# A change to a kernel

A Trainium2 kernel in raw Bass. Each change is traced through the code before it is run; then its result is given, and at the end why.

## The inputs

The reference program's inputs, by name, type and shape:

~~~text
L0_attn_x: float32 [16, 256, 128]
L0_attn_w_qkv: float32 [384, 128]
L0_attn_b_qkv: float32 [384]
L0_attn_w_proj: float32 [128, 128]
L0_attn_b_proj: float32 [128]
L0_attn_pos_independent: float32 [32, 2]
L0_ffn_Wqkv: float32 [6, 128, 3072]
L0_ffn_q_scale: float32 [6, 64]
L0_ffn_k_scale: float32 [6, 64]
L0_ffn_Wo: float32 [6, 1024, 128]
L0_ffn_ln_g: float32 [6, 128]
L0_ffn_ln_b: float32 [6, 128]
L0_ffn_W1: float32 [6, 128, 682]
L0_ffn_b1: float32 [6, 682]
L0_ffn_W2: float32 [6, 341, 128]
L0_ffn_b2: float32 [6, 128]
~~~

## The kernel

This version passes the check below. Parts that the changes do not touch are left out, as marked.

~~~python
from contextlib import ExitStack
import concourse.bass as bass
import numpy as np
from concourse import mybir
F32 = mybir.dt.float32
BF16 = mybir.dt.bfloat16
ALU = mybir.AluOpType
ACT = mybir.ActivationFunctionType
AX = mybir.AxisListType.X
P = 128
B, T, D = 16, 256, 128
TQ = T // P
H = 16
HD0 = D // H
STRIP = 32
HPC0 = P // STRIP
NC0 = H // HPC0
HD = 64
HPC = P // HD
NCH = H // HPC
L = 6
WIN = 32
FI = 341
FC = 3
WO_AT = {1: (0, 4), 2: (4, 5), 3: (5, 6), 4: (6, 8)}
KB = P + WIN
S0W = 3 * P
EPS = 1e-5
MASKED = -1e30
NORM_GUARD = 1e-24
SWAP = [(r + 16) % 32 for r in range(32)]
ORDER = [16 * a + r if r < 16 else HD // 2 + 16 * a + r - 16 for a in range(2) for r in range(32)]
C_ID, C_CAUSAL, C_LOCAL, C_COS, C_SIN, C_BLK, C_ONE, C_POS = 0, 128, 512, 832, 1344, 1856, 1984, 1985
C_N = C_POS + 2 * P
A_Q, A_K, A_V, A_P, A_N = 0, 512, 1024, 1152, 1280
V_BQ, V_BK, V_BV, V_BP, V_POS, V_N = 0, 4, 8, 9, 10, 11
WCH = 3 * P
WA_N = NCH * WCH + 4
F_O, F_1, F_2, F_V = 0, 1024, 1792, 2176
F_G, F_B, F_B1, F_B2 = F_V, F_V + 1, F_V + 2, F_V + 8
WF_N = F_V + 9
def sequence_kernel(nc, x, consts, toeplitz, hope_w, hope_v, attn_w, ffn_w, out):
    with ExitStack() as ctx:
        def sb(name, shape, dt=F32):
            return ctx.enter_context(nc.sbuf_tensor(name, shape, dt))
        def sem(name):
            return ctx.enter_context(nc.semaphore(name))
        stream = sb("stream", [P, B * T])
        skip = sb("skip", [P, B * T])
        cst = sb("cst", [P, C_N])
        toep = sb("toep", [P, 8 * S0W])
        hw = sb("hw", [P, A_N])
        hv = sb("hv", [P, V_N])
        wa = sb("wa", [P, WA_N])
        wf = sb("wf", [P, WF_N])
        identb = sb("identb", [P, P], BF16)
        causalb = sb("causalb", [P, S0W], BF16)
        localb = sb("localb", [P, 2 * KB], BF16)
        mean_w = sb("mean_w", [P, P])
        eps = sb("eps", [P, 1])
        hbias = sb("hbias", [P, 8])
        qh = sb("qh", [P, NC0, T])
        kh = sb("kh", [P, NC0, T])
        v0 = sb("v0", [P, TQ, H, HD0 + 1])
        nmax0 = sb("nmax0", [P, H, TQ])
        prob0 = sb("prob0", [P, 2, S0W])
        pt0 = sb("pt0", [P, 2, S0W])
        rec0 = sb("rec0", [P, TQ * H])
        ao0 = sb("ao0", [P, TQ, D])
        aot0 = sb("aot0", [P, T])
        dev = sb("dev", [P, T])
        dsq = sb("dsq", [P, T])
        logv = sb("logv", [P, T])
        rstd = sb("rstd", [P, T])
        xn = sb("xn", [P, T])
        xs = sb("xs", [P, T])
        cosw = sb("cosw", [P, 2 * T])
        sinw = sb("sinw", [P, 2 * T])
        sq = sb("sq", [P, 2 * T])
# ... lines 80 to 98 left out
        xm = sb("xm", [P, T])
        xs2 = sb("xs2", [P, T])
        fval = sb("fval", [P, FC, T])
        fgate = sb("fgate", [P, FC, T])
        fact = sb("fact", [P, FC, T])
        fh = sb("fh", [P, FC, T])
        total = sb("total", [P, 4, T * B // 4])
        def bank(name):
            return ctx.enter_context(nc.psum_tensor(name, [P, 512], F32))
        QK0, QK1, NV, S0, S1, TT, OO, FF = [bank(n) for n in ("QK0", "QK1", "NV", "S0", "S1", "TT", "OO", "FF")]
# ... lines 109 to 117 left out
        t0_done = sem("t0_done")
# ... lines 119 to 122 left out
        v_done = sem("v_done")
# ... lines 124 to 128 left out
        y_done = sem("y_done")
        fmean_done = sem("fmean_done")
        fvar_done = sem("fvar_done")
        w1_done = sem("w1_done")
        w2_done = sem("w2_done")
# ... lines 134 to 137 left out
        ln_ready = sem("ln_ready")
        k0_ready = sem("k0_ready")
        v0_ready = sem("v0_ready")
        max0_ready = sem("max0_ready")
        pt0_ready = sem("pt0_ready")
        rec0_ready = sem("rec0_ready")
        ao0_ready = sem("ao0_ready")
        x1_ready = sem("x1_ready")
        tables_ready = sem("tables_ready")
        xs_ready = sem("xs_ready")
        v_ready = sem("v_ready")
        qkc_ready = sem("qkc_ready")
        qkx_ready = sem("qkx_ready")
# ... lines 151 to 156 left out
        xm_ready = sem("xm_ready")
# ... lines 158 to 160 left out
        fxn_ready = sem("fxn_ready")
        fval_ready = sem("fval_ready")
        fh_ready = sem("fh_ready")
        xnew_ready = sem("xnew_ready")
# ... lines 165 to 180 left out
        fgate_ready = sem("fgate_ready")
        fact_ready = sem("fact_ready")
        qks_ready = sem("qks_ready")
        qkr_ready = sem("qkr_ready")
        kr_ready = sem("kr_ready")
        consts_in = sem("consts_in")
        hope_in = sem("hope_in")
        x_in = sem("x_in")
        wa_in = sem("wa_in")
        wf_in = sem("wf_in")
        out_in = sem("out_in")
        FIRST = 1
        block = ctx.enter_context(nc.Block())
        def slot(t, n):
            return t[:, bass.ds(n * T, T)]
        def present(p, lag, k0, k1):
            return k0 if p >= lag else k1
        def pipeline(eng, step, before_layer=None):
            with eng.Fori(0, L) as l:
                if before_layer:
                    before_layer(l)
                n0 = l * B
                for p in range(NCH):
                    step(n0, n0, 0, p, True, False, False)
                for p in range(NCH):
                    step(n0, n0 + 1, 1, p, True, True, False)
                with eng.Fori(2, B) as s:
                    for p in range(NCH):
                        step(n0, n0 + s, s, p, True, True, True)
                for p in range(NCH):
                    step(n0, n0 + B, B, p, False, True, True)
                step(n0, n0 + B + 1, B + 1, 0, False, False, True)
        @block.sync
        def _(sp):
            sp.dma_start(cst[:, :], consts).then_inc(consts_in, 16)
            sp.dma_start(hw[:, :], hope_w).then_inc(hope_in, 16)
            sp.dma_start(hv[:, :], hope_v).then_inc(hope_in, 16)
            sp.dma_start(toep[:, :], toeplitz).then_inc(hope_in, 16)
            for g in range(4):
                nb_ = B // 4
                sp.dma_start(stream[:, g * nb_ * T:(g + 1) * nb_ * T].rearrange("p (b t) -> p b t", t=T),
                             x[g * nb_:(g + 1) * nb_].rearrange("b p t -> p b t")).then_inc(x_in, 16)
            for l in range(L):
                sp.wait_ge(v_done, l * (B * NCH) + FIRST)
                sp.wait_ge(tables_ready, l + FIRST)
                sp.dma_start(wa[:, :], attn_w[l]).then_inc(wa_in, 16)
                sp.wait_ge(xnew_ready, l * B + FIRST)
                sp.dma_start(wf[:, :], ffn_w[l]).then_inc(wf_in, 16)
            for g in range(4):
                sp.wait_ge(total_ready, g + 1 + FIRST)
                sp.dma_start(out[g * 4:(g + 1) * 4].rearrange("b p t -> p b t"),
                             total[:, g, :].rearrange("p (b t) -> p b t", t=T)).then_inc(out_in, 16)
            sp.wait_ge(out_in, 64)
        @block.tensor
        def _(pe):
# ... lines 236 to 240 left out
            def norm_sums(src, k, b):
                pe.wait_ge(log_ready, b * 2 + k + FIRST)
                mm(FF[:, 0:T], mean_w[:, :], src, start=True, stop=True).then_inc(mean_done, 1)
                pe.wait_ge(dsq_ready, b * 2 + k + 1 + FIRST)
                mm(FF[:, 0:T], mean_w[:, :], dsq[:, :], start=True, stop=True).then_inc(var_done, 1)
# ... lines 246 to 255 left out
            with pe.Fori(0, B) as b:
# ... lines 257 to 320 left out
                mm(FF[:, 0:T], hw[:, A_P:A_P + P], aot0[:, :], start=True, stop=True).then_inc(y0_done, 1)
                pe.wait_ge(x1_ready, b + 1 + FIRST)
                norm_sums(slot(skip, b), 1, b)
            def step(n0, n, s, p, k0, k1, k2):
                G = n * NCH + p
                if p == 0 and k0 and not k1:
                    pe.wait_ge(wa_in, n0 + 16)
                if k0:
                    w, qk = p * WCH, (QK0, QK1)[p % 2]
                    if p == 0:
                        pe.wait_ge(xs_ready, n + 1 + FIRST)
                    pe.wait_ge(sq_ready, G - 1 + FIRST)
                    for i in range(2):
                        last = mm(qk[:, i * T:(i + 1) * T], wa[:, w + i * P:w + (i + 1) * P], xs[:, :],
                                  start=True, stop=True)
                    last.then_inc(qk_done, 1)
                    pe.wait_ge(guard_ready, G + FIRST)
                    for t in range(TQ):
                        last = mm(NV[:, t * P:(t + 1) * P], xs[:, t * P:(t + 1) * P],
                                  wa[:, w + 2 * P:w + 3 * P], start=True, stop=True)
                    last.then_inc(v_done, 1)
                if k2 and p == 0:
                    pe.wait_ge(fh_ready, n - 1 + FIRST)
                    for j in range(FC):
                        last = mm(FF[:, 0:T], wf[:, F_2 + j * P:F_2 + (j + 1) * P], fh[:, j, :],
                                  start=(j == 0), stop=(j == FC - 1))
                    last.then_inc(w2_done, 1)
                if k1:
                    if p == 1:
                        pe.wait_ge(wf_in, n0 + 16)
                        pe.wait_ge(xnew_ready, n - 1 + FIRST)
                    if p in WO_AT:
                        c0, c1 = WO_AT[p]
# ... lines 354 to 369 left out
                if k1 and p == 5:
                    pe.wait_ge(fdsq_ready, n + FIRST)
                    mm(FF[:, 0:T], mean_w[:, :], dsq[:, :], start=True, stop=True).then_inc(fvar_done, 1)
                if k1 and p == 6:
                    up(n, 1)
                if present(p, 2, k0, k1):
                    par = p % 2
                    pe.wait_ge(p_ready, G - 2 + FIRST)
# ... lines 378 to 399 left out
                        last = mm(o[:, i, :], pt[:, par, i * P:(i + 1) * P], vs[:, q4, 0, i, :],
                                  start=False, stop=(i == HPC - 1))
                    last.then_inc(pv_done, 1)
                if k0:
                    pe.wait_ge(sq_ready, G + 1 + FIRST)
                    pe.wait_ge(v_ready, G + 1 + FIRST)
                    mm(NV[:, 0:T], blk, sq[:, T:2 * T], start=True, stop=True)
                    for t in range(TQ):
# ... lines 408 to 420 left out
                    pe.wait_ge(xs2_ready, n + FIRST)
                    mm(FF[:, 0:T], mean_w[:, :], xs2[:, :], start=True, stop=True).then_inc(fmean_done, 1)
                if k1 and p == 5:
                    up(n, 0)
                if k1 and p == 6:
                    up(n, 2)
            def up(n, j):
                pe.wait_ge(fxn_ready, n + FIRST)
                if j:
                    pe.wait_ge(fval_ready, (n - 1) * FC + j + FIRST)
                for i in range(2):
                    w = F_1 + (2 * j + i) * P
                    last = mm(FF[:, i * T:(i + 1) * T], wf[:, w:w + P], xn[:, :], start=True, stop=True)
                last.then_inc(w1_done, 1)
            pipeline(pe, step)
        @block.vector
        def _(dve):
            v = nc.vector
            for own in (setup_ready, casts_ready, hbias_ready, dev_ready, ln_ready, k0_ready, v0_ready,
                        max0_ready, pt0_ready, rec0_ready, ao0_ready, x1_ready, tables_ready, xs_ready, v_ready,
                        qkc_ready, qkx_ready, guard_ready, max_ready, nb_ready, ptp_ready, rec_ready, ao_ready,
                        xm_ready, xs2_ready, fdev_ready, fnorm_ready, fxn_ready, fval_ready, fh_ready,
                        xnew_ready, total_ready):
# ... lines 444 to 446 left out
            v.memset(v0[:, :, :, :], 1.0)
            v.memset(vs[:, :, :, :, :], 1.0)
            v.memset(vp[:, :, :, :], 1.0)
            v.memset(xs[:, :], 0.0)
            v.memset(xs2[:, :], 0.0).then_inc(setup_ready, 1)
            dve.wait_ge(setup_ready, 1 + FIRST)
            dve.wait_ge(consts_in, 16)
# ... lines 454 to 463 left out
            def norm(src, dst, k, b):
                dve.wait_ge(mean_done, b * 2 + k + 1 + FIRST)
                dve.wait_ge(ln_ready, b * 2 + k + FIRST)
                v.tensor_tensor(dev[:, :], src, FF[:, 0:T], ALU.subtract).then_inc(dev_ready, 1)
                dve.wait_ge(rstd_ready, b * 2 + k + 1 + FIRST)
                v.tensor_tensor(dst, dev[:, :], rstd[:, :], ALU.mult).then_inc(ln_ready, 1)
# ... lines 470 to 506 left out
                v.scalar_tensor_tensor(slot(skip, b), FF[:, 0:T], hv[:, V_BP:V_BP + 1], slot(stream, b),
                                       ALU.add, ALU.add).then_inc(x1_ready, 1)
                norm(slot(skip, b), slot(stream, b), 1, b)
            def before_layer(l):
                dve.wait_ge(wa_in, l * 16 + 16)
                sc = NCH * WCH
                dve.wait_ge(qks_ready, l * (B * NCH) + FIRST)
                for i in range(2):
                    v.tensor_scalar(cosw[:, i * T:(i + 1) * T], cst[:, C_COS + i * T:C_COS + (i + 1) * T],
                                    wa[:, sc + 2 * i:sc + 2 * i + 1], None, ALU.mult)
                for i in range(2):
                    last = v.tensor_scalar(sinw[:, i * T:(i + 1) * T], cst[:, C_SIN + i * T:C_SIN + (i + 1) * T],
                                           wa[:, sc + 2 * i + 1:sc + 2 * i + 2], None, ALU.mult)
                last.then_inc(tables_ready, 1)
                dve.wait_ge(tables_ready, l + 1 + FIRST)
            def step(n0, n, s, p, k0, k1, k2):
                G = n * NCH + p
                if k0 and p == 0:
                    dve.wait_ge(v_done, G + FIRST)
                    dve.wait_ge(xnew_ready, n0 + FIRST)
                    src = slot(stream, s)
                    v.tensor_copy(xs[0:HD, :], src[0:HD, :])
                    v.tensor_copy(xs[HD:P, 1:T], src[HD:P, 0:T - 1]).then_inc(xs_ready, 1)
                if present(p, 1, k0, k1):
                    dve.wait_ge(n_done, G + FIRST)
                    dve.wait_ge(log2_ready, G - 1 + FIRST)
                    v.tensor_scalar(ng[:, :], NV[:, 0:T + 4], NORM_GUARD, None, ALU.max).then_inc(guard_ready, 1)
                if k1 and p == 5:
                    dve.wait_ge(fmean_done, n + FIRST)
                    v.tensor_tensor(dev[:, :], xs2[:, :], FF[:, 0:T], ALU.subtract).then_inc(fdev_ready, 1)
                if k1 and p == 6:
                    value(n, 0)
                if k1 and p == 7:
                    value(n, 2)
                if k0:
                    dve.wait_ge(qk_done, G + 1 + FIRST)
                    if p >= 2 or k1:
# ... lines 544 to 549 left out
                    if present(p, 5, k0, k1):
                        dve.wait_ge(pv_done, G - 4 + FIRST)
                    v.transpose(ptp[:, (p - 3) % 2, :, :], pb[0:WIN, (p - 3) % 2, :, 0:WIN]).then_inc(ptp_ready, 1)
                if k2 and p == 0:
                    dve.wait_ge(w2_done, n - 1 + FIRST)
                    v.scalar_tensor_tensor(slot(stream, s - 2), FF[:, 0:T], wf[:, F_B2:F_B2 + 1], xm[:, :],
                                           ALU.add, ALU.add).then_inc(xnew_ready, 1)
                if k0:
                    dve.wait_ge(v_done, G + 1 + FIRST)
                    nv = NV[:, 0:T].rearrange("p (t i e) -> p t i e", t=TQ, i=HPC)
                    v.tensor_copy(vs[:, p % 4, :, :, 0:HD], nv)
                    v.tensor_copy(vp[:, p % 4, :, 0:HD], nv[P - WIN:P, 0, :, :]).then_inc(v_ready, 1)
                if k1 and p == 4:
                    dve.wait_ge(y_done, n + FIRST)
                    dve.wait_ge(xnew_ready, n - 1 + FIRST)
                    v.tensor_tensor(xm[:, :], FF[:, 0:T], slot(stream, s - 1), ALU.add).then_inc(xm_ready, 1)
                    dve.wait_ge(xm_ready, n + FIRST)
                    v.tensor_copy(xs2[0:HD, :], xm[0:HD, :])
                    v.tensor_copy(xs2[HD:P, 1:T], xm[HD:P, 0:T - 1]).then_inc(xs2_ready, 1)
                if k1 and p == 5:
                    dve.wait_ge(frstd_ready, n + FIRST)
                    v.scalar_tensor_tensor(dev[:, :], dev[:, :], wf[:, F_G:F_G + 1], rstd[:, :], ALU.mult, ALU.mult)\
                        .then_inc(fnorm_ready, 1)
                    dve.wait_ge(fnorm_ready, n + FIRST)
                    v.tensor_scalar(xn[:, :], dev[:, :], wf[:, F_B:F_B + 1], None, ALU.add)\
                        .then_inc(fxn_ready, 1)
                if k1 and p == 6:
                    value(n, 1)
                if present(p, 2, k0, k1):
                    par = p % 2
                    dve.wait_ge(s_done, G - 1 + FIRST)
# ... lines 581 to 601 left out
                    v.tensor_tensor(ao[:, (p - 3) % 2, :, :].rearrange("p t (i e) -> p (t i) e", e=HD), o[:, :, 0:HD],
                                    rec[:, :].unsqueeze(2).to_broadcast([P, 4, HD]), ALU.mult)\
                        .then_inc(ao_ready, 1)
                if k1 and p == 7:
                    dve.wait_ge(fact_ready, n + FIRST)
                    dve.wait_ge(fval_ready, n * FC + FIRST)
                    v.tensor_tensor(fh[:, :, :], fval[:, :, :], fact[:, :, :], ALU.mult).then_inc(fh_ready, 1)
            def value(n, j):
                dve.wait_ge(fgate_ready, (n - 1) * FC + j + 1 + FIRST)
                v.tensor_scalar(fval[:, j, :], FF[:, 0:T], wf[:, F_B1 + 2 * j:F_B1 + 2 * j + 1], None, ALU.add)\
                    .then_inc(fval_ready, 1)
            dve.wait_ge(ln_ready, 2 * B + FIRST)
            pipeline(dve, step, before_layer)
            dve.wait_ge(xnew_ready, L * B + FIRST)
            for g in range(4):
                w = B * T // 4
                v.tensor_tensor(total[:, g, :], stream[:, g * w:(g + 1) * w], skip[:, g * w:(g + 1) * w], ALU.add)\
                    .then_inc(total_ready, 1)
        @block.scalar
        def _(act):
# ... lines 622 to 629 left out
            def norm(k, b):
                act.wait_ge(dev_ready, b * 2 + k + 1 + FIRST)
                a(dsq[:, :], dev[:, :], ACT.Square).then_inc(dsq_ready, 1)
                act.wait_ge(var_done, b * 2 + k + 1 + FIRST)
                a(logv[:, :], FF[:, 0:T], ACT.Ln, bias=eps[:, 0:1]).then_inc(log_ready, 1)
                act.wait_ge(log_ready, b * 2 + k + 1 + FIRST)
                a(rstd[:, :], logv[:, :], ACT.Exp, scale=-0.5).then_inc(rstd_ready, 1)
# ... lines 637 to 652 left out
                act.wait_ge(aot0_done, b + 1 + FIRST)
                a(aot0[:, :], NV[:, 0:T], ACT.Identity, bias=hv[:, V_BV:V_BV + 1]).then_inc(aot0_ready, 1)
                norm(1, b)
            def step(n0, n, s, p, k0, k1, k2):
                G = n * NCH + p
                if present(p, 1, k0, k1):
                    act.wait_ge(guard_ready, G + FIRST)
                    act.wait_ge(rn_ready, G - 1 + FIRST)
                    a(lg[:, :], ng[:, :], ACT.Ln).then_inc(log2_ready, 1)
                    act.wait_ge(log2_ready, G + FIRST)
                    if present(p, 3, k0, k1):
                        act.wait_ge(kr_ready, G - 2 + FIRST)
                        act.wait_ge(p_ready, G - 2 + FIRST)
                    a(rn[:, (p - 1) % 2, :], lg[:, :], ACT.Exp, scale=-0.5).then_inc(rn_ready, 1)
                if k1 and p == 5:
                    act.wait_ge(fdev_ready, n + FIRST)
                    a(dsq[:, :], dev[:, :], ACT.Square).then_inc(fdsq_ready, 1)
                if k1 and p == 6:
                    gate(n, 0)
                if k1 and p == 7:
                    gate(n, 2)
                if present(p, 3, k0, k1):
                    act.wait_ge(t_done, G - 2 + FIRST)
                    if present(p, 5, k0, k1):
                        act.wait_ge(pv_done, G - 4 + FIRST)
                    a(pt[:, (p - 3) % 2, :], TT[:, :], ACT.Copy).then_inc(pt_ready, 1)
                if k0:
                    act.wait_ge(qkx_ready, G + 1 + FIRST)
                    act.wait_ge(n_done, G + FIRST)
                    a(sq[:, :], (QK0, QK1)[p % 2][:, :], ACT.Square).then_inc(sq_ready, 1)
                if k1 and p == 5:
                    act.wait_ge(fvar_done, n + FIRST)
                    a(logv[:, :], FF[:, 0:T], ACT.Ln, bias=eps[:, 0:1]).then_inc(flog_ready, 1)
                    act.wait_ge(flog_ready, n + FIRST)
                    a(rstd[:, :], logv[:, :], ACT.Exp, scale=-0.5).then_inc(frstd_ready, 1)
                if k1 and p == 6:
                    gate(n, 1)
                if k1 and p == 7:
                    act.wait_ge(fgate_ready, n * FC + FIRST)
                    a(fact[:, :, :], fgate[:, :, :], ACT.Gelu).then_inc(fact_ready, 1)
                    nc.scalar.preload_act_table_set("natural_log_exp_and_others")
                if present(p, 2, k0, k1):
                    par = p % 2
                    act.wait_ge(nb_ready, G - 1 + FIRST)
                    if present(p, 4, k0, k1):
                        act.wait_ge(t_done, G - 3 + FIRST)
                        act.wait_ge(ptp_ready, G - 3 + FIRST)
                    for i, sc in enumerate((S0, S1)):
                        k, r = TQ * i, T + i
                        a(pa[:, par, i, :], sc[:, 0:P], ACT.Exp, bias=nb[:, par, k:k + 1],
                          scale=rn[:, par, r:r + 1])
                        k, r = k + 1, r + HPC
                        last = a(pb[:, par, i, :], sc[:, KB:2 * KB], ACT.Exp, bias=nb[:, par, k:k + 1],
                                 scale=rn[:, par, r:r + 1])
                    last.then_inc(p_ready, 1)
                if present(p, 4, k0, k1):
                    c = (p - 4) % NCH
                    act.wait_ge(aot_done, G - 3 + FIRST)
                    if c == 0 and k1:
                        act.wait_ge(y_done, n + FIRST)
                    a(aot[:, c, :], TT[:, 0:T], ACT.Copy).then_inc(aot_ready, 1)
            def gate(n, j):
                act.wait_ge(w1_done, (n - 1) * FC + j + 1 + FIRST)
                b1 = F_B1 + 2 * j + 1
                a(fgate[:, j, :], FF[:, T:2 * T], ACT.Identity, bias=wf[:, b1:b1 + 1]).then_inc(fgate_ready, 1)
            pipeline(act, step)
        @block.gpsimd
        def _(pool):
            g = nc.gpsimd
            for own in (qks_ready, qkr_ready, kr_ready):
                pool.sem_inc(own, FIRST)
            def step(n0, n, s, p, k0, k1, k2):
                G = n * NCH + p
                if present(p, 1, k0, k1):
                    par = (p - 1) % 2
                    pool.wait_ge(qkr_ready, G + FIRST)
                    pool.wait_ge(rn_ready, G + FIRST)
                    if present(p, 3, k0, k1):
                        pool.wait_ge(s_done, G - 2 + FIRST)
                    g.tensor_tensor(kr[:, par, :], qkr[:, par, T:2 * T], rn[:, par, 0:T], ALU.mult)\
                        .then_inc(kr_ready, 1)
                if k0:
                    par = p % 2
                    pool.wait_ge(qkx_ready, G + 1 + FIRST)
                    g.tensor_tensor(qks[:, par, :], qkx[:, par, :], sinw[:, :], ALU.mult).then_inc(qks_ready, 1)
                    pool.wait_ge(qks_ready, G + 1 + FIRST)
                    if p >= 2 or k1:
                        pool.wait_ge(s_done, G - 1 + FIRST)
                    g.tensor_tensor(qkr[:, par, :], qkc[:, par, :], qks[:, par, :], ALU.add).then_inc(qkr_ready, 1)
            pipeline(pool, step)
def constants():
    c = np.zeros((P, C_N), np.float32)
    c[:, C_ID:C_ID + P] = np.eye(P, dtype=np.float32)
# ... lines 746 to 764 left out
    for k, sc in enumerate((8.0 * scale, 1.0 / scale)):
        at = C_COS + k * T
        c[:, at:at + T] = np.tile((cos * sc).T[ORDER], (2, 1))
        at = C_SIN + k * T
        c[:, at:at + T] = np.tile((sin * sign * sc).T[ORDER], (2, 1))
# ... lines 770 to 788 left out
def kernel(**inputs):
# ... lines 790 to 799 left out
    for at, bt, k in ((A_Q, V_BQ, 0), (A_K, V_BK, 1)):
# ... lines 801 to 814 left out
    attn_w = np.zeros((L, P, WA_N), f)
    parts = np.stack([w[:, :, 0][..., order], w[:, :, 1][..., order], w[:, :, 2]], 3)
    attn_w[:, :, :NCH * WCH] = parts.reshape(L, D, NCH * WCH)
    for i, (nm, at) in enumerate((("q", order), ("q", partner), ("k", order), ("k", partner))):
        sc = g[f"L0_ffn_{nm}_scale"][:, at]
        attn_w[:, :HD, NCH * WCH + i] = sc
        attn_w[:, HD:, NCH * WCH + i] = sc
    ffn_w = np.zeros((L, P, WF_N), f)
# ... lines 823 to 841 left out
    for name, arr in (("x", x), ("consts", consts), ("toeplitz", toeplitz), ("hope_w", hope_w), ("hope_v", hope_v),
# ... lines 843 to 845 left out
        args.append(nc.dram_tensor(f"in_{name}", arr.shape, mybir.dt.from_np(arr.dtype), kind="ExternalInput").ap())
    args.append(nc.dram_tensor("out_y", (B, D, T), F32, kind="ExternalOutput").ap())
# ... lines 848 to 851 left out
~~~

## The check

Each version is built for the chip and then run in the instruction-level simulator with its race detector on. The run must end, and the outputs must be finite and agree with the reference within bounds. A version can fail by a data race, a semaphore race, a deadlock, NaN or inf, wrong values, a read of memory that it has not written, or a refusal by the build. The simulator fills memory that was never written with NaN and refuses most reads of bytes that still belong to an earlier tile.

## Change 1, to the kernel above

~~~diff
--- before.py
+++ after.py
@@ -4,6 +4,7 @@
 from concourse import mybir
 F32 = mybir.dt.float32
 BF16 = mybir.dt.bfloat16
+F32R = mybir.dt.float32r
 ALU = mybir.AluOpType
 ACT = mybir.ActivationFunctionType
 AX = mybir.AxisListType.X
@@ -22,7 +23,7 @@
 WIN = 32
 FI = 341
 FC = 3
-WO_AT = {1: (0, 4), 2: (4, 5), 3: (5, 6), 4: (6, 8)}
+WO_AT = {3: (0, 5), 4: (5, 8)}
 KB = P + WIN
 S0W = 3 * P
 EPS = 1e-5
@@ -36,9 +37,14 @@
 V_BQ, V_BK, V_BV, V_BP, V_POS, V_N = 0, 4, 8, 9, 10, 11
 WCH = 3 * P
 WA_N = NCH * WCH + 4
-F_O, F_1, F_2, F_V = 0, 1024, 1792, 2176
-F_G, F_B, F_B1, F_B2 = F_V, F_V + 1, F_V + 2, F_V + 8
-WF_N = F_V + 9
+F_O = 0
+F_1 = F_O + NCH * P
+F_G = F_1 + 2 * FC * P
+F_B = F_G + 1
+F_B1 = F_B + 1
+F_2 = F_B1 + 2 * FC
+F_B2 = F_2 + FC * P
+WF_N = F_B2 + 1
 def sequence_kernel(nc, x, consts, toeplitz, hope_w, hope_v, attn_w, ffn_w, out):
     with ExitStack() as ctx:
         def sb(name, shape, dt=F32):
@@ -48,8 +54,6 @@
         stream = sb("stream", [P, B * T])
         skip = sb("skip", [P, B * T])
         cst = sb("cst", [P, C_N])
-        toep = sb("toep", [P, 8 * S0W])
-        hw = sb("hw", [P, A_N])
         hv = sb("hv", [P, V_N])
         wa = sb("wa", [P, WA_N])
         wf = sb("wf", [P, WF_N])
@@ -58,22 +62,31 @@
         localb = sb("localb", [P, 2 * KB], BF16)
         mean_w = sb("mean_w", [P, P])
         eps = sb("eps", [P, 1])
-        hbias = sb("hbias", [P, 8])
-        qh = sb("qh", [P, NC0, T])
-        kh = sb("kh", [P, NC0, T])
-        v0 = sb("v0", [P, TQ, H, HD0 + 1])
-        nmax0 = sb("nmax0", [P, H, TQ])
-        prob0 = sb("prob0", [P, 2, S0W])
-        pt0 = sb("pt0", [P, 2, S0W])
-        rec0 = sb("rec0", [P, TQ * H])
-        ao0 = sb("ao0", [P, TQ, D])
-        aot0 = sb("aot0", [P, T])
         dev = sb("dev", [P, T])
         dsq = sb("dsq", [P, T])
         logv = sb("logv", [P, T])
         rstd = sb("rstd", [P, T])
         xn = sb("xn", [P, T])
-        xs = sb("xs", [P, T])
+        first = ExitStack()
+        def sb0(name, shape):
+            return first.enter_context(nc.sbuf_tensor(name, shape, F32))
+        toep = sb0("toep", [P, 8 * S0W])
+        hw = sb0("hw", [P, A_N])
+        hbias = sb0("hbias", [P, 8])
+        qh = sb0("qh", [P, NC0, T])
+        kh = sb0("kh", [P, NC0, T])
+        v0 = sb0("v0", [P, TQ, H, HD0 + 1])
+        nmax0 = sb0("nmax0", [P, H, TQ])
+        prob0 = sb0("prob0", [P, 2, S0W])
+        pt0 = sb0("pt0", [P, 2, S0W])
+        rec0 = sb0("rec0", [P, TQ * H])
+        ao0 = sb0("ao0", [P, TQ, D])
+        aot0 = sb0("aot0", [P, T])
+        first.close()
+        wh = sb("wh", [P, NCH * WCH], F32R)
+        wr = sb("wr", [P, NCH * WCH], F32R)
+        xh = sb("xh", [P, T], F32R)
+        xr = sb("xr", [P, T], F32R)
         cosw = sb("cosw", [P, 2 * T])
         sinw = sb("sinw", [P, 2 * T])
         sq = sb("sq", [P, 2 * T])
@@ -102,7 +115,6 @@
         fgate = sb("fgate", [P, FC, T])
         fact = sb("fact", [P, FC, T])
         fh = sb("fh", [P, FC, T])
-        total = sb("total", [P, 4, T * B // 4])
         def bank(name):
             return ctx.enter_context(nc.psum_tensor(name, [P, 512], F32))
         QK0, QK1, NV, S0, S1, TT, OO, FF = [bank(n) for n in ("QK0", "QK1", "NV", "S0", "S1", "TT", "OO", "FF")]
@@ -144,6 +156,9 @@
         ao0_ready = sem("ao0_ready")
         x1_ready = sem("x1_ready")
         tables_ready = sem("tables_ready")
+        split_ready = sem("split_ready")
+        high_ready = sem("high_ready")
+        xh_ready = sem("xh_ready")
         xs_ready = sem("xs_ready")
         v_ready = sem("v_ready")
         qkc_ready = sem("qkc_ready")
@@ -183,11 +198,14 @@
         qks_ready = sem("qks_ready")
         qkr_ready = sem("qkr_ready")
         kr_ready = sem("kr_ready")
+        sinw_ready = sem("sinw_ready")
         consts_in = sem("consts_in")
         hope_in = sem("hope_in")
         x_in = sem("x_in")
         wa_in = sem("wa_in")
-        wf_in = sem("wf_in")
+        wo_in = sem("wo_in")
+        w1_in = sem("w1_in")
+        w2_in = sem("w2_in")
         out_in = sem("out_in")
         FIRST = 1
         block = ctx.enter_context(nc.Block())
@@ -195,21 +213,33 @@
             return t[:, bass.ds(n * T, T)]
         def present(p, lag, k0, k1):
             return k0 if p >= lag else k1
-        def pipeline(eng, step, before_layer=None):
-            with eng.Fori(0, L) as l:
-                if before_layer:
-                    before_layer(l)
-                n0 = l * B
+        def pipeline(eng, step):
+            def sequence(l, s, k1, k2, role=None, more=True):
+                if role == "first":
+                    at = (0, B - 1, B - 2, 1)
+                elif role == "second":
+                    at = (1, 0, B - 1, 2)
+                elif role == "last":
+                    at = (B - 1, B - 2, B - 3, 0 if more else None)
+                else:
+                    at = (s, s - 1, s - 2, s + 1)
                 for p in range(NCH):
-                    step(n0, n0, 0, p, True, False, False)
-                for p in range(NCH):
-                    step(n0, n0 + 1, 1, p, True, True, False)
-                with eng.Fori(2, B) as s:
-                    for p in range(NCH):
-                        step(n0, n0 + s, s, p, True, True, True)
-                for p in range(NCH):
-                    step(n0, n0 + B, B, p, False, True, True)
-                step(n0, n0 + B + 1, B + 1, 0, False, False, True)
+                    step(l, l * B + s, at, p, True, k1, k2, role)
+            sequence(0, 0, False, False, "first")
+            sequence(0, 1, True, False, "second")
+            with eng.Fori(0, L - 1) as l:
+                with eng.Fori(2, B - 1) as s:
+                    sequence(l, s, True, True)
+                sequence(l, B - 1, True, True, "last")
+                sequence(l + 1, 0, True, True, "first")
+                sequence(l + 1, 1, True, True, "second")
+            with eng.Fori(2, B - 1) as s:
+                sequence(L - 1, s, True, True)
+            sequence(L - 1, B - 1, True, True, "last", more=False)
+            for p in range(NCH):
+                step(L - 1, L * B, (None, B - 1, B - 2, None), p, False, True, True, None)
+            for p in range(3):
+                step(L - 1, L * B + 1, (None, None, B - 1, None), p, False, False, True, None)
         @block.sync
         def _(sp):
             sp.dma_start(cst[:, :], consts).then_inc(consts_in, 16)
@@ -220,16 +250,29 @@
                 nb_ = B // 4
                 sp.dma_start(stream[:, g * nb_ * T:(g + 1) * nb_ * T].rearrange("p (b t) -> p b t", t=T),
                              x[g * nb_:(g + 1) * nb_].rearrange("b p t -> p b t")).then_inc(x_in, 16)
-            for l in range(L):
-                sp.wait_ge(v_done, l * (B * NCH) + FIRST)
+            sp.dma_start(wa[:, :], attn_w[0]).then_inc(wa_in, 16)
+            sp.dma_start(wf[:, F_O:F_1], ffn_w[0, :, F_O:F_1]).then_inc(wo_in, 16)
+            sp.dma_start(wf[:, F_1:F_2], ffn_w[0, :, F_1:F_2]).then_inc(w1_in, 16)
+            sp.dma_start(wf[:, F_2:WF_N], ffn_w[0, :, F_2:WF_N]).then_inc(w2_in, 16)
+            for l in range(1, L):
+                sp.wait_ge(split_ready, l * NCH + FIRST)
                 sp.wait_ge(tables_ready, l + FIRST)
+                sp.wait_ge(sinw_ready, l + FIRST)
                 sp.dma_start(wa[:, :], attn_w[l]).then_inc(wa_in, 16)
+                sp.wait_ge(y_done, l * B + FIRST)
+                sp.dma_start(wf[:, F_O:F_1], ffn_w[l, :, F_O:F_1]).then_inc(wo_in, 16)
+                sp.wait_ge(w1_done, l * B * FC + FIRST)
+                sp.wait_ge(fxn_ready, l * B + FIRST)
+                sp.wait_ge(fgate_ready, l * B * FC + FIRST)
+                sp.wait_ge(fval_ready, l * B * FC + FIRST)
+                sp.dma_start(wf[:, F_1:F_2], ffn_w[l, :, F_1:F_2]).then_inc(w1_in, 16)
+                sp.wait_ge(w2_done, l * B + FIRST)
                 sp.wait_ge(xnew_ready, l * B + FIRST)
-                sp.dma_start(wf[:, :], ffn_w[l]).then_inc(wf_in, 16)
+                sp.dma_start(wf[:, F_2:WF_N], ffn_w[l, :, F_2:WF_N]).then_inc(w2_in, 16)
             for g in range(4):
                 sp.wait_ge(total_ready, g + 1 + FIRST)
                 sp.dma_start(out[g * 4:(g + 1) * 4].rearrange("b p t -> p b t"),
-                             total[:, g, :].rearrange("p (b t) -> p b t", t=T)).then_inc(out_in, 16)
+                             skip[:, g * 4 * T:(g + 1) * 4 * T].rearrange("p (b t) -> p b t", t=T)).then_inc(out_in, 16)
             sp.wait_ge(out_in, 64)
         @block.tensor
         def _(pe):
@@ -321,33 +364,34 @@
                 mm(FF[:, 0:T], hw[:, A_P:A_P + P], aot0[:, :], start=True, stop=True).then_inc(y0_done, 1)
                 pe.wait_ge(x1_ready, b + 1 + FIRST)
                 norm_sums(slot(skip, b), 1, b)
-            def step(n0, n, s, p, k0, k1, k2):
+            def step(l, n, at, p, k0, k1, k2, role):
                 G = n * NCH + p
-                if p == 0 and k0 and not k1:
-                    pe.wait_ge(wa_in, n0 + 16)
                 if k0:
                     w, qk = p * WCH, (QK0, QK1)[p % 2]
+                    if role == "first":
+                        pe.wait_ge(split_ready, l * NCH + p + 1 + FIRST)
                     if p == 0:
                         pe.wait_ge(xs_ready, n + 1 + FIRST)
                     pe.wait_ge(sq_ready, G - 1 + FIRST)
                     for i in range(2):
-                        last = mm(qk[:, i * T:(i + 1) * T], wa[:, w + i * P:w + (i + 1) * P], xs[:, :],
-                                  start=True, stop=True)
+                        c = w + i * P
+                        o = qk[:, i * T:(i + 1) * T]
+                        mm(o, wr[:, c:c + P], xh[:, :], start=True, stop=False)
+                        mm(o, wh[:, c:c + P], xr[:, :], start=False, stop=False)
+                        last = mm(o, wh[:, c:c + P], xh[:, :], start=False, stop=True)
                     last.then_inc(qk_done, 1)
                     pe.wait_ge(guard_ready, G + FIRST)
                     for t in range(TQ):
-                        last = mm(NV[:, t * P:(t + 1) * P], xs[:, t * P:(t + 1) * P],
-                                  wa[:, w + 2 * P:w + 3 * P], start=True, stop=True)
+                        c = w + 2 * P
+                        o, ts = NV[:, t * P:(t + 1) * P], slice(t * P, (t + 1) * P)
+                        mm(o, xr[:, ts], wh[:, c:c + P], start=True, stop=False)
+                        mm(o, xh[:, ts], wr[:, c:c + P], start=False, stop=False)
+                        last = mm(o, xh[:, ts], wh[:, c:c + P], start=False, stop=True)
                     last.then_inc(v_done, 1)
-                if k2 and p == 0:
-                    pe.wait_ge(fh_ready, n - 1 + FIRST)
-                    for j in range(FC):
-                        last = mm(FF[:, 0:T], wf[:, F_2 + j * P:F_2 + (j + 1) * P], fh[:, j, :],
-                                  start=(j == 0), stop=(j == FC - 1))
-                    last.then_inc(w2_done, 1)
                 if k1:
-                    if p == 1:
-                        pe.wait_ge(wf_in, n0 + 16)
+                    if p == 3:
+                        if role == "second":
+                            pe.wait_ge(wo_in, l * 16 + 16)
                         pe.wait_ge(xnew_ready, n - 1 + FIRST)
                     if p in WO_AT:
                         c0, c1 = WO_AT[p]
@@ -370,8 +414,6 @@
                 if k1 and p == 5:
                     pe.wait_ge(fdsq_ready, n + FIRST)
                     mm(FF[:, 0:T], mean_w[:, :], dsq[:, :], start=True, stop=True).then_inc(fvar_done, 1)
-                if k1 and p == 6:
-                    up(n, 1)
                 if present(p, 2, k0, k1):
                     par = p % 2
                     pe.wait_ge(p_ready, G - 2 + FIRST)
@@ -400,6 +442,14 @@
                         last = mm(o[:, i, :], pt[:, par, i * P:(i + 1) * P], vs[:, q4, 0, i, :],
                                   start=False, stop=(i == HPC - 1))
                     last.then_inc(pv_done, 1)
+                if k1 and p in (6, 7):
+                    up(n, p - 5)
+                if k2 and p == 1:
+                    pe.wait_ge(fh_ready, n - 1 + FIRST)
+                    for j in range(FC):
+                        last = mm(FF[:, 0:T], wf[:, F_2 + j * P:F_2 + (j + 1) * P], fh[:, j, :],
+                                  start=(j == 0), stop=(j == FC - 1))
+                    last.then_inc(w2_done, 1)
                 if k0:
                     pe.wait_ge(sq_ready, G + 1 + FIRST)
                     pe.wait_ge(v_ready, G + 1 + FIRST)
@@ -421,9 +471,11 @@
                     pe.wait_ge(xs2_ready, n + FIRST)
                     mm(FF[:, 0:T], mean_w[:, :], xs2[:, :], start=True, stop=True).then_inc(fmean_done, 1)
                 if k1 and p == 5:
+                    if role == "second":
+                        pe.wait_ge(w1_in, l * 16 + 16)
                     up(n, 0)
-                if k1 and p == 6:
-                    up(n, 2)
+                if role == "second" and p == 7:
+                    pe.wait_ge(w2_in, l * 16 + 16)
             def up(n, j):
                 pe.wait_ge(fxn_ready, n + FIRST)
                 if j:
@@ -437,7 +489,8 @@
         def _(dve):
             v = nc.vector
             for own in (setup_ready, casts_ready, hbias_ready, dev_ready, ln_ready, k0_ready, v0_ready,
-                        max0_ready, pt0_ready, rec0_ready, ao0_ready, x1_ready, tables_ready, xs_ready, v_ready,
+                        max0_ready, pt0_ready, rec0_ready, ao0_ready, x1_ready, tables_ready, split_ready, high_ready,
+                        xh_ready, xs_ready, v_ready,
                         qkc_ready, qkx_ready, guard_ready, max_ready, nb_ready, ptp_ready, rec_ready, ao_ready,
                         xm_ready, xs2_ready, fdev_ready, fnorm_ready, fxn_ready, fval_ready, fh_ready,
                         xnew_ready, total_ready):
@@ -447,7 +500,6 @@
             v.memset(v0[:, :, :, :], 1.0)
             v.memset(vs[:, :, :, :, :], 1.0)
             v.memset(vp[:, :, :, :], 1.0)
-            v.memset(xs[:, :], 0.0)
             v.memset(xs2[:, :], 0.0).then_inc(setup_ready, 1)
             dve.wait_ge(setup_ready, 1 + FIRST)
             dve.wait_ge(consts_in, 16)
@@ -507,26 +559,28 @@
                 v.scalar_tensor_tensor(slot(skip, b), FF[:, 0:T], hv[:, V_BP:V_BP + 1], slot(stream, b),
                                        ALU.add, ALU.add).then_inc(x1_ready, 1)
                 norm(slot(skip, b), slot(stream, b), 1, b)
-            def before_layer(l):
-                dve.wait_ge(wa_in, l * 16 + 16)
-                sc = NCH * WCH
-                dve.wait_ge(qks_ready, l * (B * NCH) + FIRST)
-                for i in range(2):
-                    v.tensor_scalar(cosw[:, i * T:(i + 1) * T], cst[:, C_COS + i * T:C_COS + (i + 1) * T],
-                                    wa[:, sc + 2 * i:sc + 2 * i + 1], None, ALU.mult)
-                for i in range(2):
-                    last = v.tensor_scalar(sinw[:, i * T:(i + 1) * T], cst[:, C_SIN + i * T:C_SIN + (i + 1) * T],
-                                           wa[:, sc + 2 * i + 1:sc + 2 * i + 2], None, ALU.mult)
-                last.then_inc(tables_ready, 1)
-                dve.wait_ge(tables_ready, l + 1 + FIRST)
-            def step(n0, n, s, p, k0, k1, k2):
+            def split(k, c):
+                ws = slice(c * WCH, (c + 1) * WCH)
+                v.tensor_copy(wh[:, ws], wa[:, ws]).then_inc(high_ready, 1)
+                dve.wait_ge(high_ready, k + 1 + FIRST)
+                v.tensor_tensor(wr[:, ws], wa[:, ws], wh[:, ws], ALU.subtract).then_inc(split_ready, 1)
+            def shift(n, src):
+                v.tensor_copy(xh[0:HD, :], src[0:HD, :])
+                v.tensor_copy(xh[HD:P, 1:T], src[HD:P, 0:T - 1]).then_inc(xh_ready, 1)
+                dve.wait_ge(xh_ready, n + 2 + FIRST)
+                v.tensor_tensor(xr[0:HD, :], src[0:HD, :], xh[0:HD, :], ALU.subtract)
+                v.tensor_tensor(xr[HD:P, 1:T], src[HD:P, 0:T - 1], xh[HD:P, 1:T], ALU.subtract)\
+                    .then_inc(xs_ready, 1)
+            def step(l, n, at, p, k0, k1, k2, role):
                 G = n * NCH + p
-                if k0 and p == 0:
-                    dve.wait_ge(v_done, G + FIRST)
-                    dve.wait_ge(xnew_ready, n0 + FIRST)
-                    src = slot(stream, s)
-                    v.tensor_copy(xs[0:HD, :], src[0:HD, :])
-                    v.tensor_copy(xs[HD:P, 1:T], src[HD:P, 0:T - 1]).then_inc(xs_ready, 1)
+                if role == "first" and p == 0:
+                    dve.wait_ge(wa_in, l * 16 + 16)
+                    sc = NCH * WCH
+                    for i in range(2):
+                        last = v.tensor_scalar(cosw[:, i * T:(i + 1) * T], cst[:, C_COS + i * T:C_COS + (i + 1) * T],
+                                               wa[:, sc + 2 * i:sc + 2 * i + 1], None, ALU.mult)
+                    last.then_inc(tables_ready, 1)
+                    dve.wait_ge(tables_ready, l + 1 + FIRST)
                 if present(p, 1, k0, k1):
                     dve.wait_ge(n_done, G + FIRST)
                     dve.wait_ge(log2_ready, G - 1 + FIRST)
@@ -534,10 +588,19 @@
                 if k1 and p == 5:
                     dve.wait_ge(fmean_done, n + FIRST)
                     v.tensor_tensor(dev[:, :], xs2[:, :], FF[:, 0:T], ALU.subtract).then_inc(fdev_ready, 1)
-                if k1 and p == 6:
-                    value(n, 0)
-                if k1 and p == 7:
-                    value(n, 2)
+                if k1 and p in (6, 7):
+                    value(n - 1, p - 6)
+                if k2 and p == 0:
+                    value(n - 2, 2)
+                if k2 and p == 1:
+                    dve.wait_ge(fact_ready, n - 1 + FIRST)
+                    dve.wait_ge(fval_ready, (n - 1) * FC + FIRST)
+                    dve.wait_ge(w2_done, n - 2 + FIRST)
+                    v.tensor_tensor(fh[:, :, :], fval[:, :, :], fact[:, :, :], ALU.mult).then_inc(fh_ready, 1)
+                if k2 and p == 2:
+                    dve.wait_ge(w2_done, n - 1 + FIRST)
+                    v.scalar_tensor_tensor(slot(stream, at[2]), FF[:, 0:T], wf[:, F_B2:F_B2 + 1], xm[:, :],
+                                           ALU.add, ALU.add).then_inc(xnew_ready, 1)
                 if k0:
                     dve.wait_ge(qk_done, G + 1 + FIRST)
                     if p >= 2 or k1:
@@ -550,31 +613,33 @@
                     if present(p, 5, k0, k1):
                         dve.wait_ge(pv_done, G - 4 + FIRST)
                     v.transpose(ptp[:, (p - 3) % 2, :, :], pb[0:WIN, (p - 3) % 2, :, 0:WIN]).then_inc(ptp_ready, 1)
-                if k2 and p == 0:
-                    dve.wait_ge(w2_done, n - 1 + FIRST)
-                    v.scalar_tensor_tensor(slot(stream, s - 2), FF[:, 0:T], wf[:, F_B2:F_B2 + 1], xm[:, :],
-                                           ALU.add, ALU.add).then_inc(xnew_ready, 1)
                 if k0:
                     dve.wait_ge(v_done, G + 1 + FIRST)
                     nv = NV[:, 0:T].rearrange("p (t i e) -> p t i e", t=TQ, i=HPC)
                     v.tensor_copy(vs[:, p % 4, :, :, 0:HD], nv)
                     v.tensor_copy(vp[:, p % 4, :, 0:HD], nv[P - WIN:P, 0, :, :]).then_inc(v_ready, 1)
+                    if p == NCH - 1 and at[3] is not None:
+                        shift(n + 1, slot(stream, at[3]))
+                    if role == "last" and at[3] is not None:
+                        if p == 0:
+                            dve.wait_ge(wa_in, l * 16 + 32)
+                        split((l + 1) * NCH + p, p)
                 if k1 and p == 4:
                     dve.wait_ge(y_done, n + FIRST)
                     dve.wait_ge(xnew_ready, n - 1 + FIRST)
-                    v.tensor_tensor(xm[:, :], FF[:, 0:T], slot(stream, s - 1), ALU.add).then_inc(xm_ready, 1)
+                    v.tensor_tensor(xm[:, :], FF[:, 0:T], slot(stream, at[1]), ALU.add).then_inc(xm_ready, 1)
                     dve.wait_ge(xm_ready, n + FIRST)
                     v.tensor_copy(xs2[0:HD, :], xm[0:HD, :])
                     v.tensor_copy(xs2[HD:P, 1:T], xm[HD:P, 0:T - 1]).then_inc(xs2_ready, 1)
                 if k1 and p == 5:
+                    if role == "second":
+                        dve.wait_ge(w1_in, l * 16 + 16)
                     dve.wait_ge(frstd_ready, n + FIRST)
                     v.scalar_tensor_tensor(dev[:, :], dev[:, :], wf[:, F_G:F_G + 1], rstd[:, :], ALU.mult, ALU.mult)\
                         .then_inc(fnorm_ready, 1)
                     dve.wait_ge(fnorm_ready, n + FIRST)
                     v.tensor_scalar(xn[:, :], dev[:, :], wf[:, F_B:F_B + 1], None, ALU.add)\
                         .then_inc(fxn_ready, 1)
-                if k1 and p == 6:
-                    value(n, 1)
                 if present(p, 2, k0, k1):
                     par = p % 2
                     dve.wait_ge(s_done, G - 1 + FIRST)
@@ -602,20 +667,28 @@
                     v.tensor_tensor(ao[:, (p - 3) % 2, :, :].rearrange("p t (i e) -> p (t i) e", e=HD), o[:, :, 0:HD],
                                     rec[:, :].unsqueeze(2).to_broadcast([P, 4, HD]), ALU.mult)\
                         .then_inc(ao_ready, 1)
-                if k1 and p == 7:
-                    dve.wait_ge(fact_ready, n + FIRST)
-                    dve.wait_ge(fval_ready, n * FC + FIRST)
-                    v.tensor_tensor(fh[:, :, :], fval[:, :, :], fact[:, :, :], ALU.mult).then_inc(fh_ready, 1)
-            def value(n, j):
-                dve.wait_ge(fgate_ready, (n - 1) * FC + j + 1 + FIRST)
+                if role == "second" and p == 7:
+                    dve.wait_ge(w2_in, l * 16 + 16)
+            def value(m, j):
+                dve.wait_ge(fgate_ready, m * FC + j + 1 + FIRST)
+                if j == 0:
+                    dve.wait_ge(fh_ready, m + FIRST)
                 v.tensor_scalar(fval[:, j, :], FF[:, 0:T], wf[:, F_B1 + 2 * j:F_B1 + 2 * j + 1], None, ALU.add)\
                     .then_inc(fval_ready, 1)
             dve.wait_ge(ln_ready, 2 * B + FIRST)
-            pipeline(dve, step, before_layer)
+            v.tensor_scalar(xh[:, 0:1], cst[:, C_ONE:C_ONE + 1], 0.0, None, ALU.mult)
+            v.tensor_scalar(xr[:, 0:1], cst[:, C_ONE:C_ONE + 1], 0.0, None, ALU.mult).then_inc(xh_ready, 1)
+            dve.wait_ge(xh_ready, 1 + FIRST)
+            dve.wait_ge(wa_in, 16)
+            for c in range(NCH):
+                split(c, c)
+            shift(0, slot(stream, 0))
+            pipeline(dve, step)
             dve.wait_ge(xnew_ready, L * B + FIRST)
             for g in range(4):
                 w = B * T // 4
-                v.tensor_tensor(total[:, g, :], stream[:, g * w:(g + 1) * w], skip[:, g * w:(g + 1) * w], ALU.add)\
+                v.tensor_tensor(skip[:, g * w:(g + 1) * w], stream[:, g * w:(g + 1) * w], skip[:, g * w:(g + 1) * w],
+                                ALU.add)\
                     .then_inc(total_ready, 1)
         @block.scalar
         def _(act):
@@ -653,7 +726,7 @@
                 act.wait_ge(aot0_done, b + 1 + FIRST)
                 a(aot0[:, :], NV[:, 0:T], ACT.Identity, bias=hv[:, V_BV:V_BV + 1]).then_inc(aot0_ready, 1)
                 norm(1, b)
-            def step(n0, n, s, p, k0, k1, k2):
+            def step(l, n, at, p, k0, k1, k2, role):
                 G = n * NCH + p
                 if present(p, 1, k0, k1):
                     act.wait_ge(guard_ready, G + FIRST)
@@ -667,10 +740,12 @@
                 if k1 and p == 5:
                     act.wait_ge(fdev_ready, n + FIRST)
                     a(dsq[:, :], dev[:, :], ACT.Square).then_inc(fdsq_ready, 1)
-                if k1 and p == 6:
-                    gate(n, 0)
-                if k1 and p == 7:
-                    gate(n, 2)
+                if k1 and p in (6, 7):
+                    if role == "second" and p == 6:
+                        act.wait_ge(w1_in, l * 16 + 16)
+                    gate(n - 1, p - 6)
+                if k2 and p == 0:
+                    gate(n - 2, 2)
                 if present(p, 3, k0, k1):
                     act.wait_ge(t_done, G - 2 + FIRST)
                     if present(p, 5, k0, k1):
@@ -685,10 +760,9 @@
                     a(logv[:, :], FF[:, 0:T], ACT.Ln, bias=eps[:, 0:1]).then_inc(flog_ready, 1)
                     act.wait_ge(flog_ready, n + FIRST)
                     a(rstd[:, :], logv[:, :], ACT.Exp, scale=-0.5).then_inc(frstd_ready, 1)
-                if k1 and p == 6:
-                    gate(n, 1)
-                if k1 and p == 7:
-                    act.wait_ge(fgate_ready, n * FC + FIRST)
+                if k2 and p == 0:
+                    act.wait_ge(fgate_ready, (n - 1) * FC + FIRST)
+                    act.wait_ge(fh_ready, n - 2 + FIRST)
                     a(fact[:, :, :], fgate[:, :, :], ACT.Gelu).then_inc(fact_ready, 1)
                     nc.scalar.preload_act_table_set("natural_log_exp_and_others")
                 if present(p, 2, k0, k1):
@@ -711,18 +785,28 @@
                     if c == 0 and k1:
                         act.wait_ge(y_done, n + FIRST)
                     a(aot[:, c, :], TT[:, 0:T], ACT.Copy).then_inc(aot_ready, 1)
-            def gate(n, j):
-                act.wait_ge(w1_done, (n - 1) * FC + j + 1 + FIRST)
+            def gate(m, j):
+                act.wait_ge(w1_done, m * FC + j + 1 + FIRST)
+                if j == 0:
+                    act.wait_ge(fact_ready, m + FIRST)
                 b1 = F_B1 + 2 * j + 1
                 a(fgate[:, j, :], FF[:, T:2 * T], ACT.Identity, bias=wf[:, b1:b1 + 1]).then_inc(fgate_ready, 1)
             pipeline(act, step)
         @block.gpsimd
         def _(pool):
             g = nc.gpsimd
-            for own in (qks_ready, qkr_ready, kr_ready):
+            for own in (qks_ready, qkr_ready, kr_ready, sinw_ready):
                 pool.sem_inc(own, FIRST)
-            def step(n0, n, s, p, k0, k1, k2):
+            def step(l, n, at, p, k0, k1, k2, role):
                 G = n * NCH + p
+                if role == "first" and p == 0:
+                    pool.wait_ge(wa_in, l * 16 + 16)
+                    sc = NCH * WCH
+                    for i in range(2):
+                        last = g.tensor_tensor(sinw[:, i * T:(i + 1) * T], cst[:, C_SIN + i * T:C_SIN + (i + 1) * T],
+                                               wa[:, sc + 2 * i + 1:sc + 2 * i + 2].to_broadcast([P, T]), ALU.mult)
+                    last.then_inc(sinw_ready, 1)
+                    pool.wait_ge(sinw_ready, l + 1 + FIRST)
                 if present(p, 1, k0, k1):
                     par = (p - 1) % 2
                     pool.wait_ge(qkr_ready, G + FIRST)
@@ -739,6 +823,7 @@
                     if p >= 2 or k1:
                         pool.wait_ge(s_done, G - 1 + FIRST)
                     g.tensor_tensor(qkr[:, par, :], qkc[:, par, :], qks[:, par, :], ALU.add).then_inc(qkr_ready, 1)
+            pool.wait_ge(ln_ready, 2 * B + FIRST)
             pipeline(pool, step)
 def constants():
     c = np.zeros((P, C_N), np.float32)
~~~

### Trace

1. Hunks in order.
 - Constants: F32R added; `WO_AT = {3: (0, 5), 4: (5, 8)}`; wf offsets re-derived.
 - SBUF: `xs` and `total` go. Stage-one buffers `toep` to `aot0` go on a stack closed before `wh, wr, xh, xr` are allocated.
 - Semaphores: split_ready, high_ready, xh_ready, sinw_ready, wo_in, w1_in, w2_in added; wf_in gone.
 - `pipeline`: layers fused, with roles "first", "second", "last" and a slot tuple `at`.
 - SP: wa and three wf pieces load apart; output leaves from `skip`.
 - PE: three F32R products per group; w2 moves to p=1, ups to p=5,6,7, WO to p=3,4.
 - DVE: `split`, `shift`, cosw at "first"; value, fh and xnew move; the final sum lands in `skip`.
 - ACT: gates and Gelu move. Pool: builds sinw and waits on ln_ready.

2. wf offsets. F_1 = 1024, F_G = 1024+768 = 1792, F_B = 1793, F_B1 = 1794..1799, F_2 = 1800, F_B2 = 2184, WF_N = 2185. The three DMAs cover 0..1024, 1024..1800 and 1800..2185, without gap or overlap. The host packing of these columns is left out (823 to 841).

3. Space. Stage one totals 12288+5120+32+4096+4096+1152+128+3072+3072+128+1024+1024 = 35232 bytes per partition. The new arrays add 12288·2+1024·2 = 26624 bytes, with 16384 and 1024 removed as well. Demand falls.

4. Aliasing: who writes the reused bytes early? On a stack allocator wh is 0..12288, wr to 24576, xh to 25600, xr to 26624, cosw to 28672, sinw to 30720, sq to 32768; old bytes run to 35232.
 - DVE writes xh, xr, wh and wr only after `dve.wait_ge(ln_ready, 2 * B + FIRST)`. The last ln_ready follows the last projection, whose chain runs through every stage-one read.
 - Pool writes sinw after its new `pool.wait_ge(ln_ready, 2 * B + FIRST)`.
 - ACT writes sq after qkx_ready, which DVE raises after that point.

5. Some early writes remain: among them, `v.memset(vs...)` and `v.memset(vp...)` run at setup, and step copies refill only columns 0:HD. Could stage one overwrite their ones? Only if vs or vp lies in the 2464 bytes after sq (32768..35232). Their declarations are in lines left out (80 to 98), so this stays open and no fault is charged.

6. xh column 0. The removed memset of xs gave zeros at the shifted rows. Now C_ONE times 0.0 writes column 0 of xh and xr, and xh_ready goes from 1 to 2, waited at `1 + FIRST`. shift(0) raises it to 3 and waits `0 + 2 + FIRST` = 3. For n=1 both are 4. Every xr subtraction has both inputs starting at the same partition, 0 or 64, so the Trainium skill's warning about SBUF inputs in different quadrants does not apply.

7. Overwriting xh. shift(n+1) runs at p=7 after `dve.wait_ge(v_done, G + 1 + FIRST)`; PE issues that chunk's qk and v products before v_done, and the skill states matmuls complete in program order. PE at n+1 waits xs_ready n+2+FIRST, exactly the count after shift(n+1). From layer 1 on, the source slot was last written by the xnew about one layer earlier, covered by `xnew_ready, n - 1 + FIRST` at p=4; in layer 0 it was last written by stage one, covered by `dve.wait_ge(ln_ready, 2 * B + FIRST)`.

8. split. Eight initial calls bring high_ready and split_ready to 9. In "last" of l=0 p=0, k=8: high_ready becomes 10, wait 8+1+1 = 10. It overwrites chunk p after that chunk's v_done on sequence 15, its last use in the layer. PE in the next "first" waits (l+1)·8+p+1+FIRST, matching. wa arrives by `wa_in, l * 16 + 32`.

9. Does SP overwrite weights too soon, for l=1? wa: split_ready ≥ 9, tables_ready ≥ 2, sinw_ready ≥ 2, so every reader is done. F_O: y_done ≥ 17, sixteen projections finished. F_1: w1_done, fgate and fval ≥ 49, fxn ≥ 17, covering all readers of 1024..1800. F_2: w2_done and xnew ≥ 17.

10. Do consumers wait for the new bytes? Layer l's sequence 0 reaches k1 in "second" (n=l·16+1). PE waits wo_in at p=3 and w1_in at p=5; DVE waits w1_in at p=5 before F_G; ACT waits at p=6 before the bias. w2 first reads at n=l·16+2; PE and DVE wait w2_in at p=7 of "second". Old F_1 is last used at "second" p=0 by gate and value j=2, before SP's condition is met, so no cycle closes.

11. Loop trips. n=0, n=1, then s=2..14, "last" 15, then next "first" (k2 slot 14, k1 slot 15) and "second" (slots 15 and 0). Slot 15 is updated at n=17 and next shifted at s=14. Layer 5 ends in a drain step n=96 with k1,k2 and n=97 p=0..2: value and gate j=2 with Gelu at p=0, w2 and fh at p=1, xnew at p=2. xnew_ready reaches 96+1.

12. FF bank, one trip n. w2 (p=1) waits fh, which waits fact and all fval, so both readers of the last up are done. WO (p=3) waits xnew n−1+FIRST, the reader of w2. fmean waits xs2, after xm read FF. fvar waits fdsq, after dev read FF. up0 waits fxn, after rstd. up1 and up2 wait fval j; value waits fgate, so ACT and DVE reads are serialized too. No collision.

13. WO needs. ACT writes aot chunk c at p=(c+4)%8, so chunks 4..7 come at p=0..3 of the next sequence. p=3 takes 0..4, p=4 takes 5..7: all can be ready. Overwriting chunk 0 waits y_done. The exact PE wait is left out (354 to 369).

14. Deadlock around Gelu and values? PE p=5 up0 → ACT gate p=6 → DVE value p=6 → PE up1 p=6 → gate and value p=7 → up2 p=7 → gate and value p=0 → Gelu p=0 → fh p=1 → w2 p=1 → xnew p=2 → WO p=3. At p=0 the gate precedes ACT's wait for qkx, and DVE's value precedes its qkx, so no loop. PE's v product at p=1 precedes w2, and DVE's guard precedes fh.

15. Reuse of gate buffers. gate j=0 waits `fact_ready, m + FIRST`; value j=0 waits `fh_ready, m + FIRST`; fact waits `fh_ready, n - 2 + FIRST`; fh waits `w2_done, n - 2 + FIRST`. All four overwrites close.

16. xm: xnew reads it at p=2, and the next xm write at p=4 waits `xnew_ready, n - 1 + FIRST`. Closed.

17. Tables. cosw's printed build and its wait are on DVE. sinw is written and read by Pool, sinw_ready l+1+FIRST after each build. The Pool operands are all SBUF, and the broadcast is along the free dimension.

18. F32R groups. `start=True` comes once per half and each half's chain ends before the next begins, so the second half's clearing of bits leaves finished data, as the Trainium skill says of `first_mm`. The high and low parts make hi·hi, hi·lo and lo·hi; only lo·lo is lost. Both operands are F32R, written by DVE with F32R outputs.

19. Output. `skip` is summed in place with identical slices; the DMA for g waits total_ready g+1+FIRST, and columns g·1024 to (g+1)·1024 match.

20. Forecast: no printed line yields a failure. The riskiest new access is the reuse of stage-one bytes, closed by the two ln_ready waits except for the unseen placement of buffers written at setup, such as vs and vp. A pass is expected.

Verdict before the run: it passes the check (chance of passing: 77 in 100).

### Result

The version passed the check.

## Why change 1 passed

A near version failed with a data race:

~~~text
RaceCondition: Single-core race (core 0)
WRITE(pt0) without proper synchronization with prior op WRITE(sinw) which is Pool instruction #7, but this WRITE is only synchronized with Pool instructions through #4.
Prior Instruction I-8511 :  PL TensorTensor out=[dt.float32@sinw_set+256:[[512, 128], [1, 256]]] in=[dt.float32@cst_set+1600:[[2241, 128], [1, 256]], dt.float32@wa_set+3075:[[3076, 128], [0, 256]]] op=AluOpType.mult  update:S[sinw_ready]++1
Current Instruction I-4052 : DVE TensorCopy wait:S[t0_done]>=R[DVE_tmp_4041] out=[dt.float32@pt0_set:[[768, 128], [1, 384]]] in=[dt.float32@TT_set:[[512, 128], [1, 384]]]  update:S[pt0_ready]++1
~~~

From that version to this one:

~~~diff
--- before.py
+++ after.py
@@ -824,4 +824,5 @@
                         pool.wait_ge(s_done, G - 1 + FIRST)
                     g.tensor_tensor(qkr[:, par, :], qkc[:, par, :], qks[:, par, :], ALU.add).then_inc(qkr_ready, 1)
+            pool.wait_ge(ln_ready, 2 * B + FIRST)
             pipeline(pool, step)
 def constants():
~~~

Closing the `first` stack lets later arrays take the bytes of `toep` to `aot0`, so each later writer must wait until stage one is over. Pool is the engine most easily missed. It now builds `sinw`, and in the near version the printed lines before that build wait only on `wa_in`. SP issues the first `wa` load without waiting for stage one.

The printed sizes, laid end to end from where `toep` begins, put `sinw` at bytes 28672 to 30720 and `pt0` at 29984 to 33056. The second half of `sinw` (29696 to 30720) therefore meets `pt0`, and the first half meets `prob0`.

The near version lacked `pool.wait_ge(ln_ready, 2 * B + FIRST)`. Its message names exactly that pair: Pool's write of `sinw_set+256`, and DVE's copy into `pt0_set`, ordered only through Pool instruction #4.

The added wait holds Pool until the last of the 32 stage-one norms has finished. DVE has the same wait ahead of its writes of `wh`, `wr`, `xh`, `xr` and `cosw`.

The deciding rule comes from code and message: when two engines access the same bytes under two names and at least one of them writes, the two accesses need an order between them, such as a wait. In the earlier kernel `sinw` and `pt0` were separate allocations, and DVE built `sinw` after stage one. The chip was not run.

The trace in hindsight. The forecast was right. Step 4 decided it: it placed `sinw` over stage-one bytes and closed Pool's write with `pool.wait_ge(ln_ready, 2 * B + FIRST)`, the line the near version lacks. Step 4 assumed a stack allocator; the message's `sinw` and `pt0` pair agrees with its layout. Step 5 left the placement of `vs` and `vp` open because their declarations are not printed; the pass settles it for the simulator only. Steps 2 and 13 also name left-out lines, the host packing and the PE wait on `aot`; the pass settles both there.

To carry over. When a change closes an allocation scope so that later buffers reuse its bytes, list every engine that writes those buffers and find, on each engine's queue, the wait that follows the old buffers' last use. A wait for the new buffer's input data, such as `wa_in`, does not do this when that data is produced without waiting for the old buffers' last use.
